# A change to a kernel

A Trainium2 kernel in raw Bass. Each change is traced through the code before it is run; then its result is given, and at the end why.

## The inputs

From the reference program:

~~~python
kernel_name = 'mk_cond_seq_d2_seqx_r4_d7c5d6'
~~~

The reference program's inputs, by name, type and shape:

~~~text
x: float32 [64, 64, 512]
itok_B_17_1546: int32 [64]
itok_B_1_2: int32 [64]
_lenS: int32 [64]
L0_cond_Wq: float32 [512, 512]
L0_cond_Wk: float32 [512, 512]
L0_cond_Wv: float32 [512, 512]
L0_cond_Wp: float32 [512, 512]
L0_cond_bp: float32 [512]
L0_cond_cW1: float32 [512, 2048]
L0_cond_cb1: float32 [2048]
L0_cond_cW2: float32 [2048, 512]
L0_cond_cb2: float32 [512]
L0_cond_mW1: float32 [1024, 2048]
L0_cond_mb1: float32 [2048]
L0_cond_mW2: float32 [2048, 512]
L0_cond_mb2: float32 [512]
L1_cond_W_down: float32 [3, 512, 256]
L1_cond_b_down: float32 [3, 256]
L1_cond_W_up: float32 [3, 256, 512]
L1_cond_b_up: float32 [3, 512]
L1_cond_gamma: float32 [3, 512]
L1_cond_beta: float32 [3, 512]
~~~

## The kernel

This version passes the check below. Parts that the changes do not touch are left out, as marked.

~~~python
from contextlib import ExitStack
import concourse.bass as bass
from concourse import mybir
P = 128
F32 = mybir.dt.float32
F32R = mybir.dt.float32r
I32 = mybir.dt.int32
ALU = mybir.AluOpType
ACT = mybir.ActivationFunctionType
AX_X = mybir.AxisListType.X
B, S, D = 64, 64, 512
H = 4 * D
R, KD = 3, 256
TOK = 512
NT = B * S // TOK
BT = TOK // S
DC = D // P
JH = H // P
NP = TOK // P
SCALE = float(D) ** -0.5
LN_EPS = 1e-5
W1_STAGE, W1_RING, W2_RING = 4, 8, 2
W1_AHEAD = 4
QT, QA, QC, QM = DC, DC, JH, 2 * JH
Q_PRE = QT + QA + QC
Q_ITER = QT + QM + QA + QC
G_PRE = DC + DC + JH
G_ITER = DC + JH + DC + JH
LATE = B - BT
NG = 2 * R
NPAIR = B // 2 + 2 * ((R - 1) // 2)
NSLOT = 2 * NPAIR
UNROLL = 4
LOOPS = (NPAIR - 3) // UNROLL
CB1, MB1, BP, CB2, MB2 = 0, JH, 2 * JH, 2 * JH + DC, 2 * JH + 2 * DC
NBIAS = 2 * JH + 3 * DC
def program(nc, xT, xk, w1c, w1m, w2c, w2m, wqT, wkT, wvT, wp, bias, target, role,
            wd, wu, bd, bu, gamma, beta, out):
    wa_dram = nc.dram_tensor("wa_blocks", (2 * DC, P, D), F32).ap()
    z_dram = nc.dram_tensor("z_by_batch", (B, P, DC * S), F32).ap()
    ctx = ExitStack()
    with ctx:
        def sb(name, shape, dt=F32, on=ctx):
            return on.enter_context(nc.sbuf_tensor(name, shape, dt))
        def sem(name):
            return ctx.enter_context(nc.semaphore(name))
        def f32(ap):
            return ap.bitcast(F32)
        def hl(name, shape, on=ctx):
            return sb(name + "_hi", shape, F32R, on), sb(name + "_lo", shape, F32R, on)
# ... lines 51 to 77 left out
            before = sb("before", [B, B], on=tile0)
# ... lines 79 to 95 left out
        zt = sb("zt", [P, 2, TOK], on=main)
# ... lines 97 to 138 left out
        def bank(name):
            return ctx.enter_context(nc.psum_tensor(name, [P, 512], F32))
# ... lines 141 to 144 left out
        def s_parts(bank):
            return bank[:, 0:2 * P].rearrange("p (h n) -> p h n", h=2)
        def pt_part(bank):
            return bank[:, 2 * P:3 * P]
        def y_parts(bank):
            return bank[:].rearrange("p (c h n) -> p c h n", c=2, h=2)
# ... lines 151 to 171 left out
        xr_loaded, xr_sum = sem("xr_loaded"), sem("xr_summed")
        zt_s, z_ready, z_stored = sem("z_unclipped"), sem("z_ready"), sem("z_stored")
        const_in, const_s, pool_c = sem("constants_loaded"), sem("dve_constants"), sem("pool_constants")
        ohb_s, zero_p = sem("onehot_bias"), sem("p_exp_zeroed")
# ... lines 176 to 192 left out
        def bcol(col):
            return bias_sb[:, col:col + 1]
        block = ctx.enter_context(nc.Block())
        @block.sync
        def _(sp):
# ... lines 198 to 215 left out
            def load_w1(q, k, src, reuse=True):
                if reuse:
                    sp.wait_ge(w1_lo_s, q - (W1_STAGE - 1))
                sp.dma_start(w1_st[:, k % W1_STAGE, :], src).then_inc(w1_loaded[k % W1_STAGE], 16)
            def load_w2(n, k, src, reuse=True):
                if reuse:
                    sp.wait_ge(w2_lo_s, n - (W2_RING - 1))
                sp.dma_start(w2_st[:, k % W2_RING, :], src).then_inc(w2_loaded[k % W2_RING], 16)
            def head(q, n_end, src, w2_last, w2_next):
                for c in range(W1_AHEAD):
                    load_w1(q + c, c, src[c])
                    if w2_last is w2c:
                        load_w2(n_end - 3 + c, JH - 3 + c, w2_last[JH - 3 + c] if c < 3 else w2_next[0])
                    elif c % 2:
                        load_w2(n_end - 1 + c // 2, JH - 1 + c // 2, w2_last[JH - 1] if c == 1 else w2_next[0])
            def body_m(q, n):
                for k in range(W1_AHEAD, QM):
                    load_w1(q + k, k, w1m[k])
                    if k % 2:
                        j = (k - W1_AHEAD) // 2 + 1
                        load_w2(n + j, j, w2m[j])
            def body_c(q, n):
                for k in range(W1_AHEAD, QC):
                    load_w1(q + k, k, w1c[k])
                    load_w2(n + k - 3, k - 3, w2c[k - 3], reuse=not (isinstance(n, int) and k - 3 < W2_RING))
            for k in range(W1_AHEAD):
                load_w1(2 * DC + k, k, w1c[k])
            load_w2(0, 0, w2c[0], reuse=False)
            body_c(2 * DC, 0)
            with sp.Fori(0, NT - 1) as i:
# ... lines 246 to 248 left out
                for k in range(W1_AHEAD):
                    load_w1(q + QT + k, k, w1m[k])
                body_m(q + QT, n)
                head(q + QT + QM, n + JH, wa_dram[DC:2 * DC], w2m, w2c)
                for k in range(W1_AHEAD):
                    load_w1(q + QT + QM + QA + k, k, w1c[k])
                body_c(q + QT + QM + QA, n + JH)
            q, n = (NT - 1) * Q_ITER + Q_PRE, (NT - 1) * 2 * JH + JH
            head(q, n, w1m, w2c, w2m)
            body_m(q, n)
            load_w2(n + JH - 1, JH - 1, w2m[JH - 1])
            n_end = n + JH
            def load_z(n, slot):
                for k, table in enumerate((first_t, second_t)):
                    b = sp.value_load(table[0:1, bass.ds(n, 1)], min_val=0, max_val=B - 1)
                    sp.dma_start(zs[:, slot, k, :, :].rearrange("p c s -> p (c s)"),
                                 z_dram[bass.ds(b, 1)].rearrange("o p f -> (o p) f")).then_inc(zl[slot], 16)
            def store_second(n, u):
                b = sp.value_load(second_t[0:1, bass.ds(n, 1)], min_val=0, max_val=B - 1)
                dst = out[bass.ds(b, 1)].rearrange("o s d -> (o s) d")
                sp.wait_ge(a_stored[u % UNROLL], (n - u % UNROLL) * (16 // UNROLL) + 16)
                sp.dma_start(dst, yo[S:2 * S, u % UNROLL, :]).then_inc(b_stored[u % UNROLL], 16)
# ... lines 271 to 274 left out
            for n in range(4):
                load_z(n, n)
            sp.wait_ge(w1_lo_s, q + QM)
            sp.wait_ge(w2_lo_s, n_end)
            sp.dma_start(gam[:], gamma.to_broadcast([P, R, D])).then_inc(gb_loaded, 16)
            sp.dma_start(bet[:], beta.to_broadcast([P, R, D])).then_inc(gb_loaded, 16)
# ... lines 281 to 283 left out
            def unit(m, u, load):
                if load:
                    sp.wait_ge(zl_s, m + 3)
                    load_z(m + 6, (u + 2) % 4)
                if not isinstance(m, int) or m:
                    store_second(m - 1, u + UNROLL - 1)
            sp.wait_ge(z_stored, NT * 16)
# ... lines 291 to 301 left out
        def _(pool):
# ... lines 303 to 319 left out
            def load_xk(t, p):
                pool.dma_start(xk_st[:, p % 2, :], xk[bass.ds(t * NP + p, 1)].rearrange("o p d -> (o p) d")
                               ).then_inc(xk_loaded[p % 2], 16)
# ... lines 323 to 329 left out
            with pool.Fori(0, NT - 1) as i:
# ... lines 331 to 335 left out
                pool.dma_start(x_st[:], xT[bass.ds(nxt, 1)].rearrange("o p c n -> (o p) c n")).then_inc(x_loaded, 16)
                pool.wait_ge(z_ready, i * DC + DC)
                pool.dma_start(z_dram[bass.ds(i * BT, BT)].rearrange("b p f -> p b f"),
                               zb[:].rearrange("p b c s -> p b (c s)")).then_inc(z_stored, 16)
# ... lines 340 to 344 left out
            pool.dma_start(l1_st[:], wu.rearrange("p r k n -> p r (k n)")).then_inc(l1_loaded[1], 16)
            pool.wait_ge(z_ready, NT * DC)
            pool.dma_start(z_dram[(NT - 1) * BT:NT * BT].rearrange("b p f -> p b f"),
                           zb[:].rearrange("p b c s -> p b (c s)")).then_inc(z_stored, 16)
            def inverse_std(n, slot):
                pool.wait_ge(ve_s, n + 1)
                nc.gpsimd.tensor_tensor(rstd[:, slot:slot + 1], veps[:, slot:slot + 1], mhalf[:],
                                        ALU.pow).then_inc(rstd_s, 1)
            def store_first(n, u):
                b = pool.value_load(first_t[0:1, bass.ds(n, 1)], min_val=0, max_val=B - 1)
                dst = out[bass.ds(b, 1)].rearrange("o s d -> (o s) d")
                pool.wait_ge(yo_s, n + 1)
                pool.dma_start(dst, yo[0:S, u % UNROLL, :]).then_inc(a_stored[u % UNROLL], 16)
# ... lines 358 to 370 left out
        def _(act):
# ... lines 372 to 375 left out
            def product(m):
                act.wait_ge(wa_mm, m + 1)
                if m == DC:
                    act.wait_ge(w1_lo_s, DC)
                    act.wait_ge(wa_stored, 16)
                k = m % DC
                nc.scalar.copy(w1_st[:, :, k * P:(k + 1) * P],
                               acc[k][:].rearrange("p (j n) -> p j n", j=DC)).then_inc(wa_out, 1)
            def split_w1(q, k):
                if isinstance(q, int) and q < 2 * DC:
                    act.wait_ge(wa_out, DC if q < DC else 2 * DC)
                else:
                    act.wait_ge(w1_loaded[k % W1_STAGE], (q - 2 * DC - k % W1_STAGE) * (16 // W1_STAGE) + 16)
                nc.scalar.copy(w1_hi[:, k % W1_RING, :], w1_st[:, k % W1_STAGE, :]).then_inc(w1_hi_s, 1)
            def split_w2(n, k):
                act.wait_ge(w2_loaded[k % W2_RING], (n - k % W2_RING) * (16 // W2_RING) + 16)
                act.wait_ge(acc_mm, n - 1)
                nc.scalar.copy(w2_hi[:, k % W2_RING, :], w2_st[:, k % W2_RING, :]).then_inc(w2_hi_s, 1)
            def split_x(t, c):
                if isinstance(t, int) and t == 0:
                    act.wait_ge(x0_loaded, 16)
                else:
                    act.wait_ge(x_loaded, t * 16)
                nc.scalar.copy(x_hi[:, c, :], x_st[:, c, :]).then_inc(x_hi_s, 1)
            def softmax(m):
                act.wait_ge(nmx_s, m + 1)
                for k in range(2):
                    r = slice(k * S, (k + 1) * S)
                    ins = nc.scalar.activation(pe_[r, r], s_sb[r, :], ACT.Exp, bias=nmx[r, :], scale=SCALE,
                                               accum_out=rs[r, :])
                ins.then_inc(exp_s, 1)
            def split_xk(m, p):
                act.wait_ge(xk_loaded[p % 2], (m - p % 2) * 8 + 16)
                nc.scalar.copy(xk_hi[:], xk_st[:, p % 2, :]).then_inc(xk_hi_s, 1)
            def split_pt(m, bank):
                act.wait_ge(pt_mm, m + 1)
                nc.scalar.copy(pt_hl[:, 0], pt_part(bank)).then_inc(pt_hi_s, 1)
            def split_y(m, p, h):
                act.wait_ge(y_sum, m * 2 + h + 1)
                nc.scalar.copy(y_hi[:, 2 * h:2 * h + 2, p * P:(p + 1) * P], y_sb[:, 2 * h:2 * h + 2]).then_inc(y_hi_s, 1)
            def attention(m, s):
                p = s // 4
                if s % 4 == 0:
                    softmax(m + p)
                if s % 4 == 1:
                    split_pt(m + p, sp_bank)
                    split_xk(m + p, p)
                if s % 4 == 2:
                    split_y(m + p, p, 0)
                    split_y(m + p, p, 1)
            def stage_a(g, q, pos):
                for c in range(DC):
                    act.wait_ge(h_mm, g + c + 1)
                    nc.scalar.activation(a_hi[:, c, :], hb[c % 2][:], ACT.Identity,
                                         bias=bcol(BP + c)).then_inc(h_hi_s, 1)
                    split_w1(q + c + W1_AHEAD, pos + c + W1_AHEAD)
            def gelu(g, j, col):
                act.wait_ge(h_mm, g + j + 1)
                act.wait_ge(h_lo_s, g + j - 1)
                nc.scalar.activation(h_hi[:, j % 2, :], hb[j % 2][:], ACT.Gelu, bias=bcol(col + j))
                nc.scalar.activation(hf[:, j % 2, :], hb[j % 2][:], ACT.Gelu,
                                     bias=bcol(col + j)).then_inc(h_hi_s, 1)
            def stage_c(g, q, pos, n, x_next):
                for j in range(JH):
                    split_w1(q + j + W1_AHEAD, pos + j + W1_AHEAD)
                    gelu(g, j, CB1)
                    split_w2(n + j + 1, j + 1)
                    if 4 <= j < 4 + DC:
                        split_x(x_next, j - 4)
            def stage_m(g, q, pos, n, pair, last=False):
                for j in range(JH):
                    for k in (2 * j, 2 * j + 1):
                        if not last or k + W1_AHEAD < QM:
                            split_w1(q + k + W1_AHEAD, pos + k + W1_AHEAD)
                    gelu(g, j, MB1)
                    if not last or j + 1 < JH:
                        split_w2(n + j + 1, j + 1)
                    if pair is not None:
                        attention(pair, j)
                    if last:
                        split_l1(j)
                        if j >= JH - 2:
                            split_z(j - (JH - 2), j - (JH - 2))
            def split_l1(j):
                for load, w, j0 in ((0, wd_hi, 4), (1, wu_hi, 10)):
                    if j0 <= j < j0 + R:
                        act.wait_ge(l1_loaded[load], 16)
                        nc.scalar.copy(w[:, j - j0].rearrange("p k n -> p (k n)"), l1_st[:, j - j0, :]).then_inc(l1_hi, 1)
            def split_z(n, u):
                if isinstance(n, int) and n < 2:
                    act.wait_ge(l1_lo, 2 * R)
                slot = u % 4
                act.wait_ge(zl[slot], (n - slot) * 8 + 32)
                src = zs[:, slot].rearrange("p k c s -> p c k s")
                nc.scalar.copy(z_hi[:, u % 2].rearrange("p c (k s) -> p c k s", k=2), src)
                nc.scalar.copy(zf[:, slot].rearrange("p c (k s) -> p c k s", k=2), src).then_inc(zh_s, 1)
            def cms_hi(t):
                for c in range(DC):
                    act.wait_ge(cf_s, t * DC + c + 1)
                    nc.scalar.copy(c_hi[:, c, :], cf[:, c, :]).then_inc(c_hi_s, 1)
# ... lines 476 to 504 left out
            for k in range(2, DC):
                split_w1(DC + k, DC + k)
            stage_a(DC, QT, QT)
            act.wait_ge(row_in, 2 * R * 16)
            act.wait_ge(w2_loaded[0], 16)
            nc.scalar.copy(w2_hi[:, 0, :], w2_st[:, 0, :]).then_inc(w2_hi_s, 1)
            for j in range(JH):
                split_w1(QT + QA + j + W1_AHEAD, j + W1_AHEAD)
                gelu(2 * DC, j, CB1)
                if j == 0:
# ... lines 515 to 520 left out
            with act.Fori(0, NT - 1) as i:
# ... lines 522 to 524 left out
                for c in range(DC):
# ... lines 526 to 528 left out
                    act.wait_ge(h_mm, g + c + 1)
                    nc.scalar.copy(t_hi[:, c, :], hb[c % 2][:]).then_inc(h_hi_s, 1)
                    split_w1(q + c + W1_AHEAD, c + W1_AHEAD)
                stage_m(g + DC, q + QT, QT, n, i * NP + NP)
                stage_a(g + DC + JH, q + QT + QM, QT + QM)
                stage_c(g + 2 * DC + JH, q + QT + QM + QA, 0, n + JH, i + 2)
            cms_hi(NT - 1)
            g, q, n = (NT - 1) * G_ITER + G_PRE, (NT - 1) * Q_ITER + Q_PRE, (NT - 1) * 2 * JH + JH
            stage_m(g, q, 0, n, None, last=True)
            def gelu_pair(n, slot):
                act.wait_ge(d_mm, n + 1)
                nc.scalar.activation(hs[:, slot, :], d_ps[slot][:, 0:KD], ACT.Gelu).then_inc(gelu_s, 1)
            def unit(n, u, z, d):
                act.wait_ge(ht_mm, n + 1)
                nc.scalar.copy(ht_hi[:, u % 2, :], ht_ps[u % 2][:, 0:KD]).then_inc(ht_hi_s, 1)
                if z:
                    split_z(n + 2, u + 2)
                if d:
                    gelu_pair(n + 1, (u + 1) % 2)
            gelu_pair(0, 0)
            for n in range(2):
                unit(n, n, True, True)
            with act.Fori(0, LOOPS) as k:
                for u in range(UNROLL):
                    unit(k * UNROLL + (2 + u), 2 + u, True, True)
            for n in range(LOOPS * UNROLL + 2, NPAIR):
                unit(n, n, n + 2 < NPAIR, n + 1 < NPAIR)
        @block.vector
        def _(dve):
            nc.vector.memset(pe_[:], 0.0).then_inc(zero_p, 1)
            nc.vector.memset(ones[:], 1.0).then_inc(const_s, 1)
            dve.wait_ge(pool_c, 7)
            nc.vector.tensor_copy(ident_r[:], ident[:]).then_inc(const_s, 1)
            def split_projection(n, lo, hi, src):
                dve.wait_ge(qw_hi, n + 1)
                nc.vector.tensor_tensor(lo, src, f32(hi), ALU.subtract).then_inc(qw_lo, 1)
            nc.vector.memset(ones2f[:], 1.0).then_inc(ones_s, 1)
            dve.wait_ge(ones_s, 1)
            nc.vector.tensor_copy(ones2[:], ones2f[:]).then_inc(ones_s, 1)
            for k in range(DC):
                split_projection(2 * k, t_lo[:, k, :], t_hi[:, k, :], xr[:, k, :])
                split_projection(2 * k + 1, y_lo[:, k, :], y_hi[:, k, :], zb_rows[:, k, :])
            def product(k):
                dve.wait_ge(wa_mm, k + 1)
                nc.vector.tensor_copy(w1_st[:, :, k * P:(k + 1) * P],
                                      acc[k][:].rearrange("p (j n) -> p j n", j=DC)).then_inc(wa_out, 1)
            def onehot_bias():
                dve.wait_ge(const_in, 32)
                nc.vector.tensor_copy(tgt_f[:], tgt_i[:]).then_inc(const_s, 1)
                dve.wait_ge(const_s, 3)
                for c in range(DC):
                    nc.vector.tensor_scalar(ohb[:, c, :], tgt_f[:], iota_p[:, c:c + 1], bcol(CB2 + c),
                                            ALU.is_equal, ALU.add).then_inc(ohb_s, 1)
            did = [0]
            def link(ins):
                did[0] += 1
                ins.then_inc(sort_v, 1)
                dve.wait_ge(sort_v, did[0])
            def sort_groups():
                dve.wait_ge(sort_in, 16)
                link(nc.vector.tensor_copy(role_f[:], role_i[:]))
                link(nc.vector.tensor_scalar(role_f[:], role_f[:], 0.0, float(R - 1), ALU.max, ALU.min))
                link(nc.vector.tensor_copy(batch_f[:, 0:1], iota_p[0:B, 0:1]))
                link(nc.vector.memset(batch_f[:, 1:2], 1.0))
                link(nc.vector.tensor_copy(batch_f[:, 2:3], role_f[:]))
                link(nc.vector.tensor_scalar(group_f[:], batch_f[:, 0:1], float(LATE), float(R), ALU.is_ge, ALU.mult))
                link(nc.vector.tensor_tensor(group_f[:], group_f[:], role_f[:], ALU.add))
                link(nc.vector.tensor_scalar(onehot[:], iota_f[0:B, 0:NG], group_f[:], None, ALU.is_equal))
            def sort_slots():
                dve.wait_ge(sort_mm, 2)
                for r in range(NG):
                    link(nc.vector.tensor_scalar(flags[:], even[:], y_bank[0:B, NG + r:NG + r + 1], None, ALU.is_lt))
                    link(nc.vector.reduce_sum(half[:, r:r + 1], flags[:], AX_X))
                link(nc.vector.memset(start[:, 0:1], 0.0))
                for r in range(1, NG):
                    link(nc.vector.scalar_tensor_tensor(out=start[:, r:r + 1], in0=half[:, r - 1:r], scalar=2.0,
                                                        in1=start[:, r - 1:r], op0=ALU.mult, op1=ALU.add))
                link(nc.vector.tensor_tensor(rank_r[:], y_bank[0:B, 0:NG], start[:], ALU.add))
                link(nc.vector.tensor_tensor(rank_r[:], rank_r[:], onehot[:], ALU.mult))
                link(nc.vector.reduce_sum(rank[:], rank_r[:], AX_X))
                link(nc.vector.tensor_scalar(slot1[:], iota_f[0:B, :], rank[:], None, ALU.is_equal))
            def sort_pairs():
                dve.wait_ge(sort_mm, 3)
                link(nc.vector.tensor_copy(slots[:].rearrange("o v n k -> o (v n k)"), y_bank[0:1, 64:64 + 3 * NSLOT]))
                link(nc.vector.tensor_scalar(empty[:], slots[:, 1], -1.0, 1.0, ALU.mult, ALU.add))
                for v, w in ((0, 0), (2, 1)):
                    link(nc.vector.tensor_scalar(fill[:, w], empty[:, :, 0], slots[:, v, 0, 0:1], None, ALU.mult))
                    link(nc.vector.tensor_tensor(pick[:, w], fill[:, w], slots[:, v, :, 0], ALU.add))
                link(nc.vector.tensor_tensor(fill[:, 2], empty[:, :, 1], pick[:, 0], ALU.mult))
                link(nc.vector.tensor_tensor(pick[:, 2], fill[:, 2], slots[:, 0, :, 1], ALU.add))
                nc.vector.tensor_copy(first_t[:], pick[:, 0]).then_inc(sorted_s, 1)
                nc.vector.tensor_copy(role_t[:], pick[:, 1]).then_inc(sorted_s, 1)
                nc.vector.tensor_copy(second_t[:], pick[:, 2]).then_inc(sorted_s, 1)
            def split_w1(q, k):
                dve.wait_ge(w1_hi_s, q + 1)
                nc.vector.tensor_tensor(w1_lo[:, k % W1_RING, :], w1_st[:, k % W1_STAGE, :],
                                        f32(w1_hi[:, k % W1_RING, :]), ALU.subtract).then_inc(w1_lo_s, 1)
            def split_w2(n, k):
                dve.wait_ge(w2_hi_s, n + 1)
                nc.vector.tensor_tensor(w2_lo[:, k % W2_RING, :], w2_st[:, k % W2_RING, :],
                                        f32(w2_hi[:, k % W2_RING, :]), ALU.subtract).then_inc(w2_lo_s, 1)
            def split_x(t, c):
                dve.wait_ge(x_hi_s, t * DC + c + 1)
                nc.vector.tensor_tensor(x_lo[:, c, :], x_st[:, c, :], f32(x_hi[:, c, :]),
                                        ALU.subtract).then_inc(x_lo_s, 1)
            def row_max(m, bank):
                dve.wait_ge(s_mm, m + 1)
                parts = s_parts(bank).rearrange("p h n -> p n h")
                for k in range(2):
                    r = slice(k * S, (k + 1) * S)
                    ins = nc.vector.reduce_sum(s_sb[r, :], parts[r, r, :], AX_X)
                ins.then_inc(s_sum, 1)
                dve.wait_ge(s_sum, m + 1)
                nc.vector.reduce_max(mx[:], s_sb[:], AX_X).then_inc(mx_s, 1)
                dve.wait_ge(mx_s, m + 1)
                nc.vector.tensor_scalar(nmx[:], mx[:], -SCALE, None, ALU.mult).then_inc(nmx_s, 1)
            def normalise_p(m):
                dve.wait_ge(exp_s, m + 1)
                nc.vector.reciprocal(rinv[:], rs[:]).then_inc(rinv_s, 1)
                dve.wait_ge(rinv_s, m + 1)
                nc.vector.tensor_scalar(pn[:], pe_[:], rinv[:], None, ALU.mult).then_inc(pn_s, 1)
            def split_xk(m, p):
                dve.wait_ge(xk_hi_s, m + 1)
                nc.vector.tensor_tensor(xk_lo[:], xk_st[:, p % 2, :], f32(xk_hi[:]),
                                        ALU.subtract).then_inc(xk_lo_s, 1)
            def split_pt(m, bank):
                dve.wait_ge(pt_hi_s, m + 1)
                nc.vector.tensor_tensor(pt_hl[:, 1], pt_part(bank), f32(pt_hl[:, 0]), ALU.subtract).then_inc(pt_lo_s, 1)
            def sum_y(m, h, bank):
                dve.wait_ge(y_mm, m * 2 + h + 1)
                nc.vector.reduce_sum(y_sb[:, 2 * h:2 * h + 2], y_parts(bank).rearrange("p c h n -> p c n h"),
                                     AX_X).then_inc(y_sum, 1)
            def split_y(m, p, h):
                dve.wait_ge(y_hi_s, m * 2 + h + 1)
                half = (slice(None), slice(2 * h, 2 * h + 2), slice(p * P, (p + 1) * P))
                nc.vector.tensor_tensor(y_lo[half], y_sb[:, 2 * h:2 * h + 2], f32(y_hi[half]),
                                        ALU.subtract).then_inc(y_lo_s, 1)
            def attention(m, s):
                p = s // 4
                if s % 4 == 0:
                    row_max(m + p, sp_bank)
                    normalise_p(m + p)
                if s % 4 == 1:
                    split_pt(m + p, sp_bank)
                    split_xk(m + p, p)
                if s % 4 == 2:
                    split_y(m + p, p, 0)
                    sum_y(m + p, 1, y_bank)
                    split_y(m + p, p, 1)
            def t_lo_half(g, c):
                dve.wait_ge(h_hi_s, g + c + 1)
                nc.vector.tensor_tensor(t_lo[:, c, :], hb[c % 2][:], f32(t_hi[:, c, :]),
                                        ALU.subtract).then_inc(h_lo_s, 1)
            def stage_a(g, q, pos, between=None):
                for c in range(DC):
                    dve.wait_ge(h_hi_s, g + c + 1)
                    nc.vector.scalar_tensor_tensor(out=a_lo[:, c, :], in0=hb[c % 2][:], scalar=bcol(BP + c),
                                                   in1=f32(a_hi[:, c, :]), op0=ALU.add,
                                                   op1=ALU.subtract).then_inc(h_lo_s, 1)
                    split_w1(q + c + W1_AHEAD, pos + c + W1_AHEAD)
                    if between and c:
                        between(c - 1)
                if between:
                    between(DC - 1)
            def h_lo_half(g, j):
                dve.wait_ge(h_hi_s, g + j + 1)
                nc.vector.tensor_tensor(h_lo[:, j % 2, :], hf[:, j % 2, :], f32(h_hi[:, j % 2, :]),
                                        ALU.subtract).then_inc(h_lo_s, 1)
            def stage_c(g, q, pos, n, x_next, more={}):
                for j in range(JH):
                    split_w1(q + j + W1_AHEAD, pos + j + W1_AHEAD)
                    h_lo_half(g, j)
                    split_w2(n + j + 1, j + 1)
                    if 4 <= j < 4 + DC:
                        split_x(x_next, j - 4)
                    if j in more:
                        more[j]()
            def stage_m(g, q, pos, n, t, pair, last=False):
                for j in range(JH):
                    for k in (2 * j, 2 * j + 1):
                        if not last or k + W1_AHEAD < QM:
                            split_w1(q + k + W1_AHEAD, pos + k + W1_AHEAD)
                    if pair is not None and j % 4 == 2:
                        sum_y(pair + j // 4, 0, y_bank)
                    h_lo_half(g, j)
                    if 1 <= j <= DC:
                        add_x(t, j - 1)
                    if not last or j + 1 < JH:
                        split_w2(n + j + 1, j + 1)
                    if pair is not None:
                        attention(pair, j)
                    if last:
                        split_l1(j)
                        if j >= JH - 2:
                            split_z(j - (JH - 2), j - (JH - 2))
            def split_l1(j):
                for w_hi, w_lo, j0, at in ((wd_hi, wd_lo, 4, 0), (wu_hi, wu_lo, 10, R)):
                    if j0 <= j < j0 + R:
                        r = j - j0
                        dve.wait_ge(l1_hi, at + r + 1)
                        nc.vector.tensor_tensor(w_lo[:, r].rearrange("p k n -> p (k n)"), l1_st[:, r, :],
                                                f32(w_hi[:, r]).rearrange("p k n -> p (k n)"),
                                                ALU.subtract).then_inc(l1_lo, 1)
            def split_z(n, u):
                dve.wait_ge(zh_s, n + 1)
                nc.vector.tensor_tensor(z_lo[:, u % 2], zf[:, u % 4], f32(z_hi[:, u % 2]), ALU.subtract).then_inc(zl_s, 1)
            def batches(ap):
                return ap.rearrange("p (b s) -> p b s", s=S)
            def cms_f32(t, c, n_end):
                if c == 0:
                    dve.wait_ge(acc_mm, n_end)
                oh = ohb[:, c, bass.ds(t * BT, BT)]
                nc.vector.tensor_tensor(batches(cf[:, c, :]), batches(acc[c][:]),
                                        oh.unsqueeze(2).to_broadcast([P, BT, S]),
                                        ALU.add).then_inc(cf_s, 1)
            def add_x(t, c):
                dve.wait_ge(cf_s, t * DC + c + 1)
                dve.wait_ge(xr_loaded, t * 16 + 16)
                nc.vector.tensor_tensor(xr[:, c, :], xr[:, c, :], cf[:, c, :], ALU.add).then_inc(xr_sum, 1)
            def cms_lo(t, c):
                dve.wait_ge(c_hi_s, t * DC + c + 1)
                nc.vector.tensor_tensor(c_lo[:, c, :], cf[:, c, :], f32(c_hi[:, c, :]),
                                        ALU.subtract).then_inc(c_lo_s, 1)
            def z_chunk(t, c, n_end):
                if c == 0:
                    dve.wait_ge(acc_mm, n_end)
                    dve.wait_ge(xr_sum, t * DC + DC)
                nc.vector.scalar_tensor_tensor(out=zt[:, c % 2, :], in0=acc[c][:], scalar=bcol(MB2 + c),
                                               in1=xr[:, c, :], op0=ALU.add, op1=ALU.add).then_inc(zt_s, 1)
                dve.wait_ge(zt_s, t * DC + c + 1)
                nc.vector.tensor_scalar(zb[:, :, c, :], batches(zt[:, c % 2, :]), 0.0, 1.0,
                                        ALU.max, ALU.min).then_inc(z_ready, 1)
            for c in range(DC):
                split_x(0, c)
            dve.wait_ge(rows_loaded, 32)
            nc.vector.tensor_copy(rows_hi[:], rows_f[:]).then_inc(row_hi, 1)
            dve.wait_ge(row_hi, 1)
            nc.vector.tensor_tensor(rows_lo[:], rows_f[:], f32(rows_hi[:]), ALU.subtract).then_inc(row_lo, 1)
            for m in (0, 2):
                product(m)
            for k in range(DC):
                split_w1(k, k)
            for c in range(DC):
                t_lo_half(0, c)
                split_projection(2 * DC + 2 * c, a_lo[:, c, :], a_hi[:, c, :], wv_st[:, c, :])
                split_projection(2 * DC + 2 * c + 1, c_lo[:, c, :], c_hi[:, c, :], zb_rows[:, c, :])
            row_max(0, s_banks0[0])
            normalise_p(0)
            for p in range(NP):
                split_pt(p, s_banks0[p % 2])
                split_xk(p, p)
                if p + 1 < NP:
                    row_max(p + 1, s_banks0[(p + 1) % 2])
                if p:
                    split_y(p - 1, p - 1, 0)
                    split_y(p - 1, p - 1, 1)
                if p + 1 < NP:
                    normalise_p(p + 1)
                for h in range(2):
                    sum_y(p, h, y_banks0[h])
            split_y(NP - 1, NP - 1, 0)
            split_y(NP - 1, NP - 1, 1)
            for k in range(DC):
                split_w1(DC + k, DC + k)
            stage_a(DC, QT, QT)
            split_w2(0, 0)
            stage_c(2 * DC, QT + QA, 0, 0, 1, {1: sort_groups, 3: onehot_bias, 6: sort_slots, 12: sort_pairs})
            dve.wait_ge(ohb_s, DC)
            with dve.Fori(0, NT - 1) as i:
                g = i * G_ITER + G_PRE
                q = i * Q_ITER + Q_PRE
                n = i * (2 * JH) + JH
                t_lo_half(g, 0)
                split_w1(q + W1_AHEAD, W1_AHEAD)
                cms_f32(i, 0, n)
                cms_f32(i, 1, n)
                cms_lo(i, 0)
                t_lo_half(g, 1)
                split_w1(q + 1 + W1_AHEAD, 1 + W1_AHEAD)
                cms_f32(i, 2, n)
                cms_lo(i, 1)
                t_lo_half(g, 2)
                split_w1(q + 2 + W1_AHEAD, 2 + W1_AHEAD)
                cms_f32(i, 3, n)
                cms_lo(i, 2)
                t_lo_half(g, 3)
                split_w1(q + 3 + W1_AHEAD, 3 + W1_AHEAD)
                cms_lo(i, 3)
                stage_m(g + DC, q + QT, QT, n, i, i * NP + NP)
                qa, ga = q + QT + QM, g + DC + JH
                stage_a(ga, qa, QT + QM, between=lambda c: z_chunk(i, c, n + JH))
                stage_c(ga + DC, qa + QA, 0, n + JH, i + 2)
            g, q, n = (NT - 1) * G_ITER + G_PRE, (NT - 1) * Q_ITER + Q_PRE, (NT - 1) * 2 * JH + JH
            for c in range(DC):
                cms_f32(NT - 1, c, n)
                if c:
                    cms_lo(NT - 1, c - 1)
            cms_lo(NT - 1, DC - 1)
            stage_m(g, q, 0, n, NT - 1, None, last=True)
            n_end = n + JH
            def stats(n, u):
                dve.wait_ge(u_mm, n + 1)
                nc.vector.bn_stats(st6[:], u_ps[u % 4][:]).then_inc(st_s, 1)
            def moments(n, slot):
                nc.vector.bn_aggr(mv[:, slot], st6[:]).then_inc(mv_s, 1)
                dve.wait_ge(mv_s, n + 1)
                nc.vector.tensor_scalar(veps[:, slot:slot + 1], mv[:, slot, 1:2], LN_EPS, None, ALU.add).then_inc(ve_s, 1)
            def of_role(table, r):
                return table[:, bass.ds(r, 1), :].rearrange("p o d -> p (o d)")
            def centre(n, u, r):
                nc.vector.scalar_tensor_tensor(out=yg[:, u % 2, :], in0=u_ps[u % 4][:], scalar=mv[:, u % 2, 0:1],
                                               in1=of_role(gam, r), op0=ALU.subtract, op1=ALU.mult).then_inc(yg_s, 1)
            def scale_shift(n, u, r, reuse):
                if reuse:
                    dve.wait_ge(b_stored[u % 4], (n - u % 4) * (16 // UNROLL))
                dve.wait_ge(yg_s, n + 1)
                dve.wait_ge(rstd_s, n + 1)
                nc.vector.scalar_tensor_tensor(out=yo[:, u % 4, :], in0=yg[:, u % 2, :], scalar=rstd[:, u % 2:u % 2 + 1],
                                               in1=of_role(bet, r), op0=ALU.mult, op1=ALU.add).then_inc(yo_s, 1)
            def unit(n, u, z, tail, reuse):
                if tail:
                    r = dve.value_load(role_t[0:1, bass.ds(n - 1, 1)], min_val=0, max_val=R - 1)
                    stats(n - 1, u - 1)
                    dve.wait_ge(st_s, n)
                dve.wait_ge(ht_hi_s, n + 1)
                nc.vector.tensor_tensor(ht_lo[:, u % 2, :], ht_ps[u % 2][:, 0:KD], f32(ht_hi[:, u % 2, :]),
                                        ALU.subtract).then_inc(ht_lo_s, 1)
                if tail:
                    moments(n - 1, (u - 1) % 2)
                    centre(n - 1, u - 1, r)
                if z:
                    split_z(n + 2, u + 2)
                if tail:
                    scale_shift(n - 1, u - 1, r, reuse)
            for c in range(2):
                z_chunk(NT - 1, c, n_end)
            unit(0, 0, True, False, False)
            for c in range(2, DC):
                z_chunk(NT - 1, c, n_end)
            dve.wait_ge(gb_loaded, 32)
            for n in range(1, 5):
                unit(n, n, True, True, False)
            dve_loops = (NPAIR - 7) // UNROLL
            with dve.Fori(0, dve_loops) as k:
                for u in range(UNROLL):
                    unit(k * UNROLL + (5 + u), 5 + u, True, True, True)
            for n in range(dve_loops * UNROLL + 5, NPAIR):
                unit(n, n, n + 2 < NPAIR, True, True)
            last = NPAIR - 1
            r = dve.value_load(role_t[0:1, last:last + 1], min_val=0, max_val=R - 1)
            stats(last, last)
            dve.wait_ge(st_s, NPAIR)
            moments(last, last % 2)
            centre(last, last, r)
            scale_shift(last, last, r, True)
        @block.tensor
        def _(pe):
            def mm3(ps, w, x, first, last):
                nc.tensor.matmul(ps, w[0], x[0], start=first, stop=False)
                nc.tensor.matmul(ps, w[0], x[1], start=False, stop=False)
                return nc.tensor.matmul(ps, w[1], x[0], start=False, stop=last)
            def chunk(pair, k, cols):
                return [half[:, k, cols] for half in pair]
            ALL = slice(0, TOK)
            def w1_block(k, c):
                cols = slice(c * P, (c + 1) * P)
                return w1_hi[:, k % W1_RING, cols], w1_lo[:, k % W1_RING, cols]
            def product_rows(m, k, lhs, rhs):
                rows = slice(m * P, (m + 1) * P)
                ins = mm3(acc[m][:], chunk(lhs, k, rows), chunk(rhs, k, ALL), k == 0, k == DC - 1)
                if k == DC - 1:
                    ins.then_inc(wa_mm, 1)
            def product2(m):
                if m == 0:
                    pe.wait_ge(wa_out, DC)
                for k in range(DC):
                    if m == 0:
                        pe.wait_ge(qw_lo, 2 * DC + 2 * k + 2)
                    product_rows(m, k, (a_hi, a_lo), (c_hi, c_lo))
            def sort_counts():
                pe.wait_ge(sort_v, 8)
                nc.tensor.matmul(y_bank[0:B, 0:NG], before[:], onehot[:], start=True, stop=True).then_inc(sort_mm, 1)
                nc.tensor.matmul(y_bank[0:B, NG:2 * NG], ones[:], onehot[:], start=True, stop=True).then_inc(sort_mm, 1)
            def sort_gather():
                pe.wait_ge(sort_v, 8 + 2 * NG + 1 + (NG - 1) + 4)
                for v in range(3):
                    ins = nc.tensor.matmul(y_bank[0:1, 64 + v * NSLOT:64 + (v + 1) * NSLOT], batch_f[:, v:v + 1],
                                           slot1[:], start=True, stop=True)
                ins.then_inc(sort_mm, 1)
            def project(g, c, w, x, first=None):
                if first is not None:
                    pe.wait_ge(w1_lo_s, first)
                else:
                    pe.wait_ge(h_lo_s, g + c - 1)
                for k in range(DC):
                    ins = mm3(hb[c % 2][:], w1_block(w + c, k), chunk(x, k, ALL), k == 0, k == DC - 1)
                ins.then_inc(h_mm, 1)
            def half_step(pos, bank, kq, x, first, last, ready=None):
                for k in range(DC):
                    if ready is not None and k in (0, DC - 1):
                        pe.wait_ge(h_lo_s, ready - (k == 0))
                    ins = mm3(hb[bank][:], w1_block(pos + kq, k), chunk(x, k, ALL), first and k == 0, last and k == DC - 1)
                if last:
                    ins.then_inc(h_mm, 1)
            def second_layer(g_next, j, free=None):
                pe.wait_ge(h_lo_s, g_next)
                if free is not None:
                    pe.wait_ge(*free)
                for c in range(DC):
                    cols = slice(c * P, (c + 1) * P)
                    ins = mm3(acc[c][:], (w2_hi[:, j % W2_RING, cols], w2_lo[:, j % W2_RING, cols]),
                              (h_hi[:, j % 2, :], h_lo[:, j % 2, :]), j == 0, j == JH - 1)
                ins.then_inc(acc_mm, 1)
            def scores(m, p, bank):
                cols = slice(p * P, (p + 1) * P)
                wide = s_parts(bank)
                rest = wide[:, 1]
                for k in range(DC):
                    if k:
                        nc.tensor.matmul(rest, t_lo[:, k, cols], x_hi[:, k, cols], start=False, stop=False)
                    ins = nc.tensor.matmul(wide, t_hi[:, k, cols], x_hl[:, :, k, cols], start=k == 0,
                                           stop=k == DC - 1)
                    if k == 0:
                        nc.tensor.matmul(rest, t_lo[:, k, cols], x_hi[:, k, cols], start=False, stop=False)
                ins.then_inc(s_mm, 1)
            def turn_p(m, bank):
                pe.wait_ge(pn_s, m + 1)
                nc.tensor.transpose(pt_part(bank), pn[:], ident[:]).then_inc(pt_mm, 1)
            def values(m, h, bank):
                if h == 0:
                    pe.wait_ge(pt_lo_s, m + 1)
                    pe.wait_ge(xk_lo_s, m + 1)
                    if not isinstance(m, int) or m:
                        pe.wait_ge(y_lo_s, m * 2)
                elif bank is y_bank:
                    pe.wait_ge(y_sum, m * 2 + 1)
                wide = y_parts(bank)
                for c in range(2):
                    cols = slice((2 * h + c) * P, (2 * h + c + 1) * P)
                    nc.tensor.matmul(wide[:, c], xk_hi[:, cols], pt_hl[:], start=True, stop=False)
                    ins = nc.tensor.matmul(wide[:, c, 1], xk_lo[:, cols], pt_hl[:, 0], start=False, stop=True)
                ins.then_inc(y_mm, 1)
            def attention(m, s, before_second_layer):
                p = s // 4
                if before_second_layer:
                    if s % 4 == 2:
                        values(m + p, 0, y_bank)
                    return
                if s % 4 == 0:
                    scores(m + p, p, sp_bank)
                if s % 4 == 1:
                    turn_p(m + p, sp_bank)
                if s % 4 == 2:
                    values(m + p, 1, y_bank)
            def stage_c(g, free, more={}):
                for j in range(JH):
                    half_step(0, j % 2, j, (a_hi, a_lo), True, True, g if j == 0 else None)
                    if j:
                        second_layer(g + j, j - 1, free if j == 1 else None)
                    if j in more:
                        more[j]()
            def stage_m(g, pos, t, pair, flush=None):
                pe.wait_ge(h_lo_s, g - 1)
                half_step(pos, 0, 0, (a_hi, a_lo), True, False)
                if flush:
                    flush()
                pe.wait_ge(h_lo_s, g)
                half_step(pos, 1, 2, (a_hi, a_lo), True, False)
                pe.wait_ge(c_lo_s, t * DC + DC)
                half_step(pos, 0, 1, (c_hi, c_lo), False, True)
                if pair is not None:
                    attention(pair, 0, False)
                half_step(pos, 1, 3, (c_hi, c_lo), False, True)
                second_layer(g + 1, 0, (cf_s, t * DC + DC))
                if pair is not None:
                    attention(pair, 1, False)
                for j in range(2, JH):
                    half_step(pos, j % 2, 2 * j, (a_hi, a_lo), True, False)
                    half_step(pos, j % 2, 2 * j + 1, (c_hi, c_lo), False, True)
                    if pair is not None:
                        attention(pair, j, True)
                    second_layer(g + j, j - 1)
                    if pair is not None:
                        attention(pair, j, False)
            for k in range(DC):
# ... lines 1014 to 1030 left out
            for c in range(DC):
                project(DC, c, QT, (y_hi, y_lo), first=QT + c + 1 if c < 2 else None)
            stage_c(2 * DC, None, {4: sort_counts, 10: sort_gather})
            with pe.Fori(0, NT - 1) as i:
                g = i * G_ITER + G_PRE
# ... lines 1036 to 1038 left out
                for c in range(1, DC):
                    project(g, c, 0, (x_hi, x_lo))
                stage_m(g + DC, QT, i, i * NP + NP)
                ga = g + DC + JH
                pe.wait_ge(y_lo_s, i * (2 * NP) + 4 * NP)
                project(ga, 0, QT + QM, (y_hi, y_lo))
                second_layer(ga, JH - 1)
                for c in range(1, DC):
                    project(ga, c, QT + QM, (y_hi, y_lo))
                stage_c(ga + DC, (zt_s, i * DC + DC))
            g = (NT - 1) * G_ITER + G_PRE
            stage_m(g, 0, NT - 1, None, flush=lambda: second_layer(g, JH - 1))
            second_layer(g + JH, JH - 1)
            pe.wait_ge(l1_lo, 2 * R)
            pe.wait_ge(ones_s, 2)
            pe.wait_ge(row_in, 2 * R * 16)
            def pair_role(n):
                return pe.value_load(role_t[0:1, bass.ds(n, 1)], min_val=0, max_val=R - 1)
            def rows(ap, r):
                return ap[:, bass.ds(r, 1)].rearrange("p o n -> p (o n)")
            def down(n, u):
                r = pair_role(n)
                pe.wait_ge(zl_s, n + 1)
                ps = d_ps[u % 2][:, 0:KD]
                nc.tensor.matmul(ps, ones2[:], rows(brow[:, :, 0:KD], r), start=True, stop=False)
                for k in range(DC):
                    w = [rows(half[:, :, k, :], r) for half in (wd_hi, wd_lo)]
                    ins = mm3(ps, (z_hi[:, u % 2, k, :], z_lo[:, u % 2, k, :]), w, False, k == DC - 1)
                ins.then_inc(d_mm, 1)
            def turn(n, u):
# ... lines 1069 to 1074 left out
                ps = u_ps[u % 4]
                if isinstance(n, int) and n < 4:
                    pe.wait_ge(zt_s, (NT - 1) * DC + n + 1)
                else:
# ... lines 1079 to 1084 left out
            def up(n, u, r):
                pe.wait_ge(ht_lo_s, n + 1)
                for k in range(KD // P):
                    w = [rows(half[:, :, k, :], r) for half in (wu_hi, wu_lo)]
                    cols = slice(k * P, (k + 1) * P)
                    ins = mm3(u_ps[u % 4][:], (ht_hi[:, u % 2, cols], ht_lo[:, u % 2, cols]), w, False,
                              k == KD // P - 1)
                ins.then_inc(u_mm, 1)
            def unit(n, u, d):
                r = turn(n, u)
                if d:
                    down(n + 1, u + 1)
                up(n, u, r)
# ... lines 1098 to 1106 left out
def kernel(**inputs):
# ... lines 1108 to 1111 left out
    def rows(w):
        return w.reshape(-1, P, w.shape[-1]).transpose(1, 0, 2)
    def blocks(w):
        k, n = w.shape
        return w.reshape(k // D, DC, P, n // P, P).transpose(3, 0, 2, 1, 4).reshape(-1, P, D)
# ... lines 1117 to 1140 left out
    args = [nc.dram_tensor(n, v.shape, mybir.dt.from_np(v.dtype), kind="ExternalInput").ap() for n, v in arrays.items()]
    out = nc.dram_tensor("out", (B, S, D), F32, kind="ExternalOutput").ap()
# ... lines 1143 to 1146 left out
~~~

## The check

Each version is built for the chip and then run in the instruction-level simulator with its race detector on. The run must end, and the outputs must be finite and agree with the reference within bounds. A version can fail by a data race, a semaphore race, a deadlock, NaN or inf, wrong values, a read of memory that it has not written, or a refusal by the build. The simulator fills memory that was never written with NaN and refuses most reads of bytes that still belong to an earlier tile. The race detector takes semaphore waits and drains, with what follows from them, as order. Queue order serves between TensorE's matmuls and transposes, except in the row-tile case below; on another engine it does not order a compute instruction's write after an earlier compute instruction's read, whatever the distance. It also counts as data races, when nothing orders them, two engines on one PSUM bank and 32-partition quadrant, reads included; two matmuls from different row tiles of one tiling mode into one bank and quadrant; and two Pool instructions in which different Q7 cores both read or both write the same 16 partitions, the cores being counted from each operand's start partition. A wait on an engine's compute instruction covers its earlier compute instructions. Most reads of SBUF or PSUM bytes last written under another tensor's name are refused, padding included.

## Change 1, to the kernel above

~~~diff
--- before.py
+++ after.py
@@ -686,18 +686,21 @@
                                                    in1=f32(a_hi[:, c, :]), op0=ALU.add,
                                                    op1=ALU.subtract).then_inc(h_lo_s, 1)
                     split_w1(q + c + W1_AHEAD, pos + c + W1_AHEAD)
-                    if between and c:
-                        between(c - 1)
-                if between:
-                    between(DC - 1)
+                    if between:
+                        between(c)
             def h_lo_half(g, j):
                 dve.wait_ge(h_hi_s, g + j + 1)
                 nc.vector.tensor_tensor(h_lo[:, j % 2, :], hf[:, j % 2, :], f32(h_hi[:, j % 2, :]),
                                         ALU.subtract).then_inc(h_lo_s, 1)
-            def stage_c(g, q, pos, n, x_next, more={}):
+            def stage_c(g, q, pos, n, x_next, more={}, t=None):
                 for j in range(JH):
+                    if j == 0 and t is not None:
+                        h_lo_half(g, j)
+                        z_clip(t, DC - 2)
+                        z_clip(t, DC - 1)
                     split_w1(q + j + W1_AHEAD, pos + j + W1_AHEAD)
-                    h_lo_half(g, j)
+                    if j or t is None:
+                        h_lo_half(g, j)
                     split_w2(n + j + 1, j + 1)
                     if 4 <= j < 4 + DC:
                         split_x(x_next, j - 4)
@@ -749,15 +752,21 @@
                 dve.wait_ge(c_hi_s, t * DC + c + 1)
                 nc.vector.tensor_tensor(c_lo[:, c, :], cf[:, c, :], f32(c_hi[:, c, :]),
                                         ALU.subtract).then_inc(c_lo_s, 1)
-            def z_chunk(t, c, n_end):
+            def z_sum(t, c, n_end):
                 if c == 0:
                     dve.wait_ge(acc_mm, n_end)
                     dve.wait_ge(xr_sum, t * DC + DC)
+                if c >= 2:
+                    dve.wait_ge(z_ready, t * DC + c - 1)
                 nc.vector.scalar_tensor_tensor(out=zt[:, c % 2, :], in0=acc[c][:], scalar=bcol(MB2 + c),
                                                in1=xr[:, c, :], op0=ALU.add, op1=ALU.add).then_inc(zt_s, 1)
+            def z_clip(t, c):
                 dve.wait_ge(zt_s, t * DC + c + 1)
                 nc.vector.tensor_scalar(zb[:, :, c, :], batches(zt[:, c % 2, :]), 0.0, 1.0,
                                         ALU.max, ALU.min).then_inc(z_ready, 1)
+            def z_chunk(t, c, n_end):
+                z_sum(t, c, n_end)
+                z_clip(t, c)
             for c in range(DC):
                 split_x(0, c)
             dve.wait_ge(rows_loaded, 32)
@@ -815,9 +824,15 @@
                 split_w1(q + 3 + W1_AHEAD, 3 + W1_AHEAD)
                 cms_lo(i, 3)
                 stage_m(g + DC, q + QT, QT, n, i, i * NP + NP)
+                def z_between(c):
+                    if c in (1, 2):
+                        z_chunk(i, c - 1, n + JH)
+                    if c == DC - 1:
+                        z_sum(i, DC - 2, n + JH)
+                        z_sum(i, DC - 1, n + JH)
                 qa, ga = q + QT + QM, g + DC + JH
-                stage_a(ga, qa, QT + QM, between=lambda c: z_chunk(i, c, n + JH))
-                stage_c(ga + DC, qa + QA, 0, n + JH, i + 2)
+                stage_a(ga, qa, QT + QM, between=z_between)
+                stage_c(ga + DC, qa + QA, 0, n + JH, i + 2, t=i)
             g, q, n = (NT - 1) * G_ITER + G_PRE, (NT - 1) * Q_ITER + Q_PRE, (NT - 1) * 2 * JH + JH
             for c in range(DC):
                 cms_f32(NT - 1, c, n)
~~~

### Trace

1. The diff, in order.
 - DVE `stage_a`: `between(c - 1)` after c≥1 plus a trailing `between(DC - 1)` become `between(c)` each trip.
 - DVE `stage_c`: new argument `t`. When set, j=0 runs `h_lo_half(g, 0)`, `z_clip(t, 2)`, `z_clip(t, 3)`, then `split_w1`. It touches h_lo slot 0, zt, zb, `h_lo_s`, `z_ready`.
 - `z_chunk` is split into `z_sum` (acc, xr → zt, `zt_s`) and `z_clip` (zt → zb, `z_ready`). `z_sum` gains a wait on `z_ready` for c≥2.
 - Loop: `z_between` runs chunk 0 at c=1, chunk 1 at c=2, sums 2 and 3 at c=3. `stage_c` gets `t=i`.

2. DVE order in tile t: a_lo 0, split; a_lo 1, split, sum 0, clip 0; a_lo 2, split, sum 1, clip 1; a_lo 3, split, sum 2, sum 3; h_lo 0, clip 2, clip 3, split. Each sum and clip occurs exactly once, c rising, so `zt_s` and `z_ready` each gain 4 per tile. For t=0 the counts end at 4, for t=3 at 16, and after the last tile (t=7, still `z_chunk`) at 32.

3. Does sum 2 overwrite zt slot 0 while clip 0 reads it? The same engine's queue does not order a write after a read. The line `dve.wait_ge(z_ready, t * DC + c - 1)` gives t*4+1 for c=2, which is clip 0's increment, and t*4+2 for c=3, which is clip 1's. All increments come from DVE clips in order, so no other increment can meet these values. With t=0 they are 1 and 2; with t=3, 13 and 14; both are attainable before the sums. Slot reuse is ordered.

4. Do the clips read finished sums? `z_clip` waits `zt_s` ≥ t*DC+c+1: for c=2 that is t*4+3, for c=3 t*4+4. Between sum 3 and clip 2 only `h_lo_half` intervenes, and it does not touch zt. The Vector page warns that a same-engine read after write needs a semaphore; these waits supply it.

5. Next tile: sum(t+1, 0) writes slot 0, read last by clip(t, 2), and has no `z_ready` wait. Before it stands `dve.wait_ge(xr_sum, t * DC + DC)`, now with t+1, an increment from the `add_x` instructions of the next `stage_m`, which follow clip 2 and clip 3 on DVE. A wait on an engine's compute instruction covers its earlier compute instructions, so both slots are free. `cf_s` waits in `add_x` do the same earlier.

6. Is there a cycle from moving `h_lo_half(g, 0)` up, with g = ga+DC? It waits `h_hi_s` g+1, from ACT `gelu(g, 0)`, which follows ACT `split_w1(q + 4)` and waits `h_mm` g+1 and `h_lo_s` g-1. ACT's split needs SP's load of q+4, which waits `w1_lo_s` ≥ q+1. DVE finished indices through q+3 in `stage_a` (qa+3+4 with q = qa+4), so the count is q+4. `h_mm` g+1 comes from PE `half_step` 0, which waits `h_lo_s` g-1 and then g, the a_lo's, all before the sums. None of this needs the moved clips or split q+4. No cycle.

7. PE then runs `half_step` 1 and `second_layer(g+1, 0, free)`, waiting `h_lo_s` g+1 and `zt_s` i*4+4. On DVE sum 3 precedes h_lo 0, and sums wait only on acc_mm, xr_sum and `z_ready` 1 and 2 of the tile. `acc_mm` n+JH is raised by `second_layer(ga, JH - 1)`, issued before `project(ga, 1)`, whose result a_lo 1 already needed. Satisfiable.

8. Does the moved split lose cover? PE `stage_c` has no `w1_lo_s` wait; it relies on `h_lo_s` covering earlier DVE work. Split q+4 now follows h_lo 0, so `h_lo_s` g+1 no longer covers it. Its reader is `half_step` j=4. Just before, `second_layer(g+3, 2)` waits `h_lo_s` g+3, raised by h_lo 2, after splits q+4, q+5 and q+6. For j=1..3 the indices q+1 to q+3 were split in `stage_a`; q+3 follows a_lo 3 but is covered by `h_lo_s` g+1 or g+2 before `half_step` 3. Middle trip j=8: index q+8 is split at j=4, and h_lo 6 is waited on. Nothing uncovered.

9. w2: index 1 is split on DVE at j=0 after h_lo 0 in either order, and read at `second_layer(g+2, 1)`, covered by h_lo 1. Unaffected.

10. Write hazards of the moved instructions. h_lo slot 0 was last read by PE `second_layer` of j=14 in `stage_m`, covered by `acc_mm` n+JH before sum 0. w1_lo slot 4 was held by `project(ga, 0)`, finished before `h_mm` ga+4, on which ACT acted before its later `w1_hi_s`; the DVE split waits that. The operands keep their shapes, engines and memories: `z_sum` takes one PSUM tensor input (acc) and SBUF xr, and clip is SBUF to SBUF.

11. PSUM banks: sums 2 and 3 read acc[2], acc[3] while PE may run `half_step` 0 and 1 in hb. PE touches acc again only after `zt_s` i*4+4. The PSUM page names same bank × quadrant as the collision; the wait keeps acc's banks apart, and hb's own handshake (`h_lo_s`) is unchanged.

12. Who relied on clips preceding h_lo 0? The z store waits `z_ready` i*DC+DC, which is still clip 3. Pool issues the x_st load before that wait, so `split_x` at j=4 is not held by a cycle. Whether zb is rewritten before the store's DMA ends, and how xr is reloaded, lies in unprinted lines; clip 0 and clip 1 keep their places, clips 2 and 3 move later, and all sums precede their former release points or keep `zt_s`. No printed order is weakened there.

13. Final tile: `z_chunk` with int t=7 has `z_ready` waits 29 and 30, with clips 0 and 1 done before `unit(0, ...)`. PE `turn` on `zt_s` 28+n+1 is unaffected. Names: `z_clip` is defined later in the same function than `stage_c` but before any call with `t`; the first `stage_c` passes t=None and keeps its old order.

14. Weighing: no fault followed to a failure. The riskiest new access is sum 2 and sum 3 overwriting zt with clips 0 and 1 recent, closed by `dve.wait_ge(z_ready, t * DC + c - 1)`; next is the delayed split, closed by the two-trip slack of `second_layer`'s `h_lo_s` wait. The forecast is a pass, with the unprinted zb and xr handshakes as residual doubt.

Verdict before the run: it passes the check (chance of passing: 91 in 100).

### Result

The version passed the check.

## Why change 1 passed

A near version failed with a data race:

~~~text
RaceCondition: Single-core race (core 0)
WRITE(zt) without proper synchronization with prior op READ(zt) which is DVE instruction #338, but this WRITE is only synchronized with DVE instructions through #337.
Prior Instruction I-3795 : DVE TensorScalarPtr wait:S[z_unclipped]>=R[DVE_tmp_3333] out=[dt.float32@zb_set+64:[[2048, 128], [256, 8], [1, 64]]] in=[dt.float32@zt_set+512:[[1024, 128], [1, 512]], 0, 1] op0=AluOpType.max reverse0=False op1=AluOpType.min reverse1=False apply_transpose=False is_tensor_scalar_addr=False is_scalar_tensor_tensor=False is_tensor_tensor_scan=False negate_second_output=False  update:S[z_ready]++1
[cut]
~~~

From that version to this one:

~~~diff
--- before.py
+++ after.py
@@ -757,4 +757,6 @@
                     dve.wait_ge(acc_mm, n_end)
                     dve.wait_ge(xr_sum, t * DC + DC)
+                if c >= 2:
+                    dve.wait_ge(z_ready, t * DC + c - 1)
                 nc.vector.scalar_tensor_tensor(out=zt[:, c % 2, :], in0=acc[c][:], scalar=bcol(MB2 + c),
                                                in1=xr[:, c, :], op0=ALU.add, op1=ALU.add).then_inc(zt_s, 1)
~~~

The change pulls each chunk apart: `z_sum` writes `zt[:, c % 2, :]`, `z_clip` reads it. In the loop sums 2 and 3 now run back to back at the end of `stage_a`, so sum 3 reuses slot 1 with sum 2 as the instruction just before it and clip 1 only shortly earlier. Before the change, each `z_chunk` waited on `zt_s` between its sum and its clip, so a clip's successor in the same slot came after a later `zt_s` wait, which covers earlier DVE work.

The line that keeps it right is `dve.wait_ge(z_ready, t * DC + c - 1)`: sum 2 waits for clip 0 (t*4+1), sum 3 for clip 1 (t*4+2).

The near version lacks exactly those two lines. Its message names a WRITE of zt against a READ by the DVE clip (`in=...zt_set+512`, op0 max, op1 min, incrementing `z_ready`), synchronised only "through #337" while the read is #338. With one partition row of 1024 elements, offset 512 is slot 1, so the pair is clip 1 and, likely, sum 3.

The deciding rule is the check's: on an engine other than TensorE, queue order does not order a compute instruction's write after an earlier compute instruction's read.

On a chip. No chip run of this version is shown, and a pass in the simulator leaves that open.

The trace in hindsight. Step 3 decided it: it asked the near version's question and closed it with the `z_ready` wait, values recounted as t*4+1 and t*4+2. Step 5 closes the next tile's slot reuse by `xr_sum`. Step 8's slack holds: q+4 is split before h_lo 1, and `second_layer(g+3, 2)` waits for h_lo 2.

False step: step 6, "the a_lo's, all before the sums". The counts g-1 and g are raised by a_lo 2 and a_lo 3; by step 2's order a_lo 2 follows sum 0 and a_lo 3 follows sums 0 and 1, and only sums 2 and 3 come after both. The conclusion stands, since sums 0 and 1 need neither the moved clips nor split q+4. Step 10 stands: `acc_mm` n+JH is j=15's increment, which covers j=14, the last reader of h_lo slot 0.

Step 12 rested on left-out lines for zb and xr; the pass settles that doubt for the simulator only.

To carry over. When a sum and its consumer on VectorE are split and regrouped over a two-slot buffer, check that each slot's rewrite follows a wait from which the completion of the previous read of that slot follows, such as one on a semaphore raised by that read or by a later compute instruction of the same engine, or an explicit drain after that read, since queue order does not supply it.
